# A change to a kernel

A Trainium2 kernel in Tile for eight cores. Each change is traced through the code before it is run; then its result is given, and at the end why.

## The inputs

From the reference program:

~~~python
kernel_name = 'mk_seq_postln_d1_jaxref_r8_30e129'
~~~

The reference program's inputs, by name, type and shape, before any split over the cores:

~~~text
L0_attn_x: bfloat16 [16, 512, 128]
L0_attn_w_qkv: bfloat16 [128, 384]
L0_attn_b_qkv: bfloat16 [384]
L0_attn_w_proj: bfloat16 [128, 128]
L0_attn_b_proj: bfloat16 [128]
L0_ffn_attn_nw: bfloat16 [128]
L0_ffn_attn_nb: bfloat16 [128]
L0_ffn_wg: bfloat16 [128, 8]
L0_ffn_inter_w: bfloat16 [8, 128, 512]
L0_ffn_inter_b: bfloat16 [8, 512]
L0_ffn_output_w: bfloat16 [8, 512, 128]
L0_ffn_output_b: bfloat16 [8, 128]
L0_ffn_res_inter_w: bfloat16 [128, 512]
L0_ffn_res_inter_b: bfloat16 [512]
L0_ffn_res_output_w: bfloat16 [512, 128]
L0_ffn_res_output_b: bfloat16 [128]
L0_ffn_res_coef: bfloat16 [128, 2]
~~~

## The kernel

This version passes the check below. Lines that stand in the diff are not repeated here, as marked.

~~~python
# ... lines 1 to 3 stand in the diff
    PhysicalAddress,
    get_dma_mask_from_physical,
    logical_to_physical_core_id,
)
F32 = mybir.dt.float32
BF = mybir.dt.bfloat16
F16 = mybir.dt.float16
I32 = mybir.dt.int32
ALU = mybir.AluOpType
AF = mybir.ActivationFunctionType
AX = mybir.AxisListType
NE = 8
NB = 15
ND = NB - NE
SL = NB * 64
CAP = 1024
ISQ = 128.0 ** -0.5
GROUP = [list(range(8))]
def input_shard_spec():
    return {"L0_attn_x": (("core_a", "core_b", "hbm"), None, None)}
def kernel(tc, ins, outs):
    nc = tc.nc
    V, S, G, PE, SP = nc.vector, nc.scalar, nc.gpsimd, nc.tensor, nc.sync
    out = outs[0]
    x = ins["L0_attn_x"]
    pid = nc.vector.partition_id()
    from contextlib import ExitStack
# ... lines 31 to 50 stand in the diff
        wpj = ct([128, 128], BF, "wpj")
        S.dma_start(out=wpj[:], in_=ins["L0_attn_w_proj"][:, :])
# ... lines 53 to 190 stand in the diff
                        PE.matmul(pa[:, i, 0:129], lhsT=pT[:, k, j * 128:(j + 1) * 128], rhs=v16[:, k],
                                  start=(k == 0), stop=(k == 3))
# ... lines 193 to 229 stand in the diff
            V.tensor_copy(L[:], pl[:])
            L8 = L[:, :, 0:8]
            m8 = wt([128, 4], F32, "m8")
            V.tensor_reduce(m8[:], L8, axis=AX.X, op=ALU.max)
            m8b = m8[:].unsqueeze(2).to_broadcast([128, 4, 8])
            er = erank[:].unsqueeze(1).to_broadcast([128, 4, 8])
            t1 = wt([128, 4, 8], F32, "t1")
            V.tensor_tensor(t1[:], L8, m8b, op=ALU.is_equal)
            V.tensor_tensor(t1[:], t1[:], er, op=ALU.mult)
            ix = wt([128, 4], F32, "ix")
# ... lines 240 to 320 stand in the diff
                    PE.matmul(pr[:, j], lhsT=hr[:, c, j * 128:(j + 1) * 128], rhs=rw2[:, c], start=False, stop=(c == 3))
            t = wt([128, 4, 128], F32, "tmix")
            for j in range(4):
                V.scalar_tensor_tensor(t[:, j], pr[:, j], st["c0"][:, j:j + 1], st["xd"][:, j], op0=ALU.mult, op1=ALU.add)
# ... lines 325 to 368 stand in the diff
                if g == 0:
                    V.tensor_copy(eo[:, 0:4], pe[:])
                else:
                    V.tensor_copy(eo[:, 4:7], pe[:, 0:3])
                    V.tensor_copy(eo[0:64, 7], pe[0:64, 3])
            st["eo"] = eo
        def combine(b, off):
            st = state[b]
            mask, C, eo = st["mask"], st["C"], st["eo"]
            t6 = wt([128, 4, 8], F32, "t6")
            V.tensor_tensor(t6[:], mask[:], off.unsqueeze(1).to_broadcast([128, 4, 8]), op=ALU.mult)
            gl = wt([128, 4], F32, "gl")
            V.tensor_reduce(gl[:], t6[:], axis=AX.X, op=ALU.add)
# ... lines 382 to 388 stand in the diff
            for j in range(4):
                for s in range(8):
                    n = 128 if s < 7 else 64
                    PE.matmul(pm[:, j], lhsT=C[0:n, s, j * 128:(j + 1) * 128], rhs=eo[0:n, s], start=(s == 0), stop=(s == 7))
            for j in range(4):
                V.scalar_tensor_tensor(o[:, j], pm[:, j], cm[:, j:j + 1], st["t"][:, j], op0=ALU.mult, op1=ALU.add)
                V.bn_stats(bst[:, j], o[:, j])
                V.bn_aggr(mv[:, j], bst[:, j])
            vv = wt([128, 4], F32, "vv2")
            V.tensor_scalar(vv[:], mv[:, :, 1], 1e-5, None, op0=ALU.add)
            rr = wt([128, 4], F32, "rr2")
            G.tensor_tensor(rr[:], vv[:], mhalf[:, 0:4], op=ALU.pow)
            o16 = ct([128, 4, 128], BF, f"o16_{b}")
            for j in range(4):
                V.tensor_scalar(o16[:, j], o[:, j], mv[:, j, 0:1], rr[:, j:j + 1], op0=ALU.subtract, op1=ALU.mult)
            st["o16"] = o16
        def send(b, cc):
            o16 = state[b]["o16"][:].rearrange("p j d -> p (j d)")
            for arm in tc.SwitchCoreId([mybir.EngineType.Pool, mybir.EngineType.SP], n=128):
                r = arm.logical % 8
                base = arm.logical - r
                if r == 0:
                    srcs = 0
                    for k in range(1, 8):
                        src = logical_to_physical_core_id(base + k, arm.node_id_4)
                        srcs += get_dma_mask_from_physical(src, int(arm) % 128).bit_count()
                    cc.wait_inc(cc.sems[1 + b], srcs, acquire=[recv[:, :, b]])
                    SP.dma_start(out=out[b].rearrange("(p f) d -> p (f d)", p=128), in_=o16)
                    SP.dma_start(
                        out=out.rearrange("(r b) (p f) d -> b p r (f d)", b=2, p=128)[b][:, 1:8],
                        in_=recv[:, :, b])
                else:
                    dst = logical_to_physical_core_id(base, arm.node_id_4)
                    pa = PhysicalAddress.from_phys(dst, node_id=arm.node_id_4)
# ... lines 423 to 435 stand in the diff
            sel = wt([16, 8, NE], F32, "sel")
# ... lines 437 to 443 stand in the diff
            off1 = wt([128, NE], F32, "off1")
            V.tensor_tensor(off1[:], off0[:], state[0]["cnt"][:], op=ALU.add)
            combine(0, off0[:])
            send(0, cc)
            experts(1)
            combine(1, off1[:])
            send(1, cc)
~~~

## The check

Each version is built for the chip and then run in the instruction-level simulator with its race detector on. The run must end, and the outputs must be finite and agree with the reference within bounds. A version can fail by a data race, a semaphore race, a deadlock, NaN or inf, wrong values, a read of memory that it has not written, or a refusal by the build. The simulator fills memory that was never written with NaN and refuses most reads of bytes that still belong to an earlier tile. Tile gives a tile its slot at its first write; tiles of one tag take their slots in the order in which the code first writes them, while other ready work may be reordered; a deadlock over slots is found when the kernel is built.

## Change 1, to the kernel above

~~~diff
--- before.py
+++ after.py
@@ -1,3 +1,4 @@
+import math
 import concourse.tile as tile
 from concourse import bass, mybir
 from concourse.libnrt import (
@@ -31,20 +32,17 @@
     with ExitStack() as es:
         cp = es.enter_context(tc.tile_pool(name="const", bufs=1))
         wp = es.enter_context(tc.tile_pool(name="work", bufs=2))
-        pp = es.enter_context(tc.psum_pool(name="ps", bufs=8))
+        pp = es.enter_context(tc.psum_pool(name="ps", bufs=4))
         def ct(shape, dt, name):
             return cp.tile(shape, dt, name=name)
         def wt(shape, dt, name, bufs=None):
             return wp.tile(shape, dt, name=name)
-        def ps(shape=(128, 512), dt=F32):
-            return pp.tile(list(shape), dt, name="ps")
+        def ps(b, shape=(128, 512), dt=F32):
+            return pp.tile(list(shape), dt, name=f"ps{b}")
         cnt_mine = ct([16, NE], F32, "cnt_mine")
         cnt_all = ct([16, 8, NE], F32, "cnt_all")
         recv = ct([128, 7, 2, 512], BF, "recv")
-        xb = []
-        for b in range(2):
-            t = ct([128, 4, 128], BF, f"xb{b}")
-            xb.append(t)
+        xb = [ct([128, 4, 128], BF, f"xb{b}") for b in range(2)]
         SP.dma_start(out=xb[0][:], in_=x[0].rearrange("(p j) d -> p j d", j=4))
         wqkv = ct([128, 384], BF, "wqkv")
         S.dma_start(out=wqkv[:], in_=ins["L0_attn_w_qkv"][:, :])
@@ -53,138 +51,140 @@
         bcol = ct([128, 3], BF, "bcol")
         SP.dma_start(out=bcol[:], in_=ins["L0_attn_b_qkv"].rearrange("(c p) -> p c", p=128))
         bprow = ct([1, 128], BF, "bprow")
-        SP.dma_start(out=bprow[:], in_=ins["L0_attn_b_proj"].rearrange("(o d) -> o d", o=1))
+        S.dma_start(out=bprow[:], in_=ins["L0_attn_b_proj"].rearrange("(o d) -> o d", o=1))
         SP.dma_start(out=xb[1][:], in_=x[1].rearrange("(p j) d -> p j d", j=4))
         ncol = ct([128, 6], BF, "ncol")
-        G.dma_start(out=ncol[:, 0:1], in_=ins["L0_ffn_attn_nw"].rearrange("(p o) -> p o", o=1))
-        G.dma_start(out=ncol[:, 1:2], in_=ins["L0_ffn_attn_nb"].rearrange("(p o) -> p o", o=1))
-        G.dma_start(out=ncol[:, 2:6], in_=ins["L0_ffn_res_inter_b"].rearrange("(c p) -> p c", p=128))
         wgc = ct([128, 10], BF, "wgc")
-        G.dma_start(out=wgc[:, 0:8], in_=ins["L0_ffn_wg"][:, :])
-        G.dma_start(out=wgc[:, 8:10], in_=ins["L0_ffn_res_coef"][:, :])
-        rw1 = ct([128, 512], BF, "rw1")
-        SP.dma_start(out=rw1[:], in_=ins["L0_ffn_res_inter_w"][:, :])
-        rw2 = ct([128, 4, 128], BF, "rw2")
-        SP.dma_start(out=rw2[:], in_=ins["L0_ffn_res_output_w"].rearrange("(c p) m -> p c m", p=128))
-        rb2 = ct([1, 128], BF, "rb2")
-        SP.dma_start(out=rb2[:], in_=ins["L0_ffn_res_output_b"].rearrange("(o d) -> o d", o=1))
-        w1 = ct([128, NE * 512], BF, "w1")
-        w1v = w1[:].rearrange("m (e i) -> m e i", e=NE)
-        SP.dma_start(out=w1v, in_=ins["L0_ffn_inter_w"].rearrange("e m i -> m e i"))
-        w2 = ct([128, NE * 512], BF, "w2")
-        w2v = w2[:].rearrange("p (e c m) -> p e c m", e=NE, c=4)
+        SP.dma_start(out=wgc[:, 0:8], in_=ins["L0_ffn_wg"][:, :])
+        SP.dma_start(out=wgc[:, 8:10], in_=ins["L0_ffn_res_coef"][:, :])
+        SP.dma_start(out=ncol[:, 0:1], in_=ins["L0_ffn_attn_nw"].rearrange("(p o) -> p o", o=1))
+        SP.dma_start(out=ncol[:, 1:2], in_=ins["L0_ffn_attn_nb"].rearrange("(p o) -> p o", o=1))
+        SP.dma_start(out=ncol[:, 2:6], in_=ins["L0_ffn_res_inter_b"].rearrange("(c p) -> p c", p=128))
+        W = ct([128, NE, 1024], BF, "W")
+        SP.dma_start(out=W[:, :, 0:512], in_=ins["L0_ffn_inter_w"].rearrange("e m i -> m e i"))
         for e in range(NE):
-            SP.dma_start(out=w2v[:, e], in_=ins["L0_ffn_output_w"][e].rearrange("(c p) m -> p c m", p=128))
-        b1 = ct([8, 512], BF, "b1")
-        SP.dma_start(out=b1[:], in_=ins["L0_ffn_inter_b"][:, :])
-        b2 = ct([8, 128], BF, "b2")
-        SP.dma_start(out=b2[:], in_=ins["L0_ffn_output_b"][:, :])
-        ident32 = ct([128, 128], F32, "ident32")
-        G.memset(ident32[:], 0.0)
-        G.affine_select(out=ident32[:], in_=ident32[:], pattern=[[-1, 128]], compare_op=ALU.not_equal,
-                        fill=1.0, base=0, channel_multiplier=1)
-        identbf = ct([128, 128], BF, "identbf")
-        V.tensor_copy(identbf[:], ident32[:])
-        ident16 = ct([128, 128], F16, "ident16")
-        V.tensor_copy(ident16[:], ident32[:])
+            SP.dma_start(out=W[:, e, 512:1024].rearrange("p (c m) -> p c m", c=4),
+                         in_=ins["L0_ffn_output_w"][e].rearrange("(c p) m -> p c m", p=128))
+        Wf = W[:].rearrange("p e i -> p (e i)")
         onesbf = ct([128, 128], BF, "onesbf")
         V.memset(onesbf[:], 1.0)
-        ones16 = ct([128, 128], F16, "ones16")
-        V.memset(ones16[:], 1.0)
+        identbf = ct([128, 128], BF, "identbf")
+        G.affine_select(out=identbf[:], in_=onesbf[:], pattern=[[1, 128]], compare_op=ALU.is_equal,
+                        fill=0.0, base=0, channel_multiplier=-1)
+        ident32 = ct([128, 128], F32, "ident32")
+        V.tensor_copy(ident32[:], identbf[:])
+        ident16 = ct([128, 128], F16, "ident16")
+        V.tensor_copy(ident16[:], identbf[:])
         ones32 = ct([16, 128], F32, "ones32")
         V.memset(ones32[:], 1.0 / 16.0)
+        epsc = ct([128, 3], F32, "epsc")
+        V.memset(epsc[:, 0:1], 1e-5)
+        V.memset(epsc[:, 1:2], 1e-17)
+        V.memset(epsc[:, 2:3], math.log(2.0))
+        ones8 = ct([128, NE], F32, "ones8")
+        V.memset(ones8[:], 1.0)
+        m64 = ct([128, NE], F32, "m64")
+        V.memset(m64[:], -64.0)
+        erank = ct([128, NE], F32, "erank")
+        G.iota(erank[:], pattern=[[-1, NE]], base=NE, channel_multiplier=0, allow_small_or_imprecise_dtypes=True)
         lstrict = ct([128, 128], BF, "lstrict")
         G.affine_select(out=lstrict[:], in_=onesbf[:], pattern=[[1, 128]], compare_op=ALU.is_gt,
                         fill=0.0, base=0, channel_multiplier=-1)
         lincl = ct([128, 128], BF, "lincl")
         G.affine_select(out=lincl[:], in_=onesbf[:], pattern=[[1, 128]], compare_op=ALU.is_ge,
                         fill=0.0, base=0, channel_multiplier=-1)
+        def late_setup():
+            nonlocal iota_s, sidx, kend, e64, pidx, mhalf, rtab, rw1, rw2, rb2, b1, b2
+            G.dma_start(out=rw1[:], in_=ins["L0_ffn_res_inter_w"][:, :])
+            G.dma_start(out=rw2[:], in_=ins["L0_ffn_res_output_w"].rearrange("(c p) m -> p c m", p=128))
+            G.iota(e64[:], pattern=[[64, NE]], base=0, channel_multiplier=0, allow_small_or_imprecise_dtypes=True)
+            G.iota(kend[:], pattern=[[64, ND], [-64, NE]], base=448 - 64, channel_multiplier=0,
+                   allow_small_or_imprecise_dtypes=True)
+            G.iota(pidx[:], pattern=[[0, 1]], base=0, channel_multiplier=1, allow_small_or_imprecise_dtypes=True)
+            G.iota(iota_s[:], pattern=[[1, SL]], base=0, channel_multiplier=0, allow_small_or_imprecise_dtypes=True)
+            G.iota(sidx[:], pattern=[[128, 8]], base=0, channel_multiplier=1, allow_small_or_imprecise_dtypes=True)
+            G.dma_start(out=rb2[:], in_=ins["L0_ffn_res_output_b"].rearrange("(o d) -> o d", o=1))
+            G.dma_start(out=b1[:], in_=ins["L0_ffn_inter_b"][:, :])
+            G.dma_start(out=b2[:], in_=ins["L0_ffn_output_b"][:, :])
+            G.memset(mhalf[:], -0.5)
+            G.memset(rtab[:, 0:8], 1.0)
+            G.memset(rtab[:, 8:16], 0.0)
+        rw1 = ct([128, 512], BF, "rw1")
+        rw2 = ct([128, 4, 128], BF, "rw2")
+        rb2 = ct([1, 128], BF, "rb2")
+        b1 = ct([8, 512], BF, "b1")
+        b2 = ct([8, 128], BF, "b2")
         iota_s = ct([128, SL], F16, "iota_s")
-        G.iota(iota_s[:], pattern=[[1, SL]], base=0, channel_multiplier=0, allow_small_or_imprecise_dtypes=True)
         sidx = ct([128, 8], F32, "sidx")
-        G.iota(sidx[:], pattern=[[128, 8]], base=0, channel_multiplier=1, allow_small_or_imprecise_dtypes=True)
-        k64 = ct([128, ND, NE], F32, "k64")
-        G.iota(k64[:], pattern=[[64, ND], [0, NE]], base=0, channel_multiplier=0, allow_small_or_imprecise_dtypes=True)
+        kend = ct([128, ND, NE], F32, "kend")
         e64 = ct([128, NE], F32, "e64")
-        G.iota(e64[:], pattern=[[64, NE]], base=0, channel_multiplier=0, allow_small_or_imprecise_dtypes=True)
-        p64 = ct([128, NE], F32, "p64")
-        G.iota(p64[:], pattern=[[-64, NE]], base=448, channel_multiplier=0, allow_small_or_imprecise_dtypes=True)
-        erank = ct([128, NE], F32, "erank")
-        G.iota(erank[:], pattern=[[-1, NE]], base=NE, channel_multiplier=0, allow_small_or_imprecise_dtypes=True)
         pidx = ct([8, 1], F32, "pidx")
-        G.iota(pidx[:], pattern=[[0, 1]], base=0, channel_multiplier=1, allow_small_or_imprecise_dtypes=True)
         mhalf = ct([128, 8], F32, "mhalf")
-        G.memset(mhalf[:], -0.5)
         rtab = ct([16, 16], F32, "rtab")
-        G.memset(rtab[:, 0:8], 1.0)
-        G.memset(rtab[:, 8:16], 0.0)
-        ones8 = ct([128, NE], F32, "ones8")
-        V.memset(ones8[:], 1.0)
         ncf = ct([128, 6], F32, "ncf")
-        V.tensor_copy(ncf[:], ncol[:])
         nw, nb = ncf[:, 0:1], ncf[:, 1:2]
         wg32 = ct([128, 10], F32, "wg32")
-        V.tensor_copy(wg32[:], wgc[:])
         bcf = ct([128, 3], F32, "bcf")
-        V.tensor_copy(bcf[:], bcol[:])
+        S.preload_act_table_set("natural_log_exp_and_others")
         wT = ct([128, 3, 128], BF, "wT")
-        p0 = ps((128, 3, 128), BF)
+        p0 = ps(1, (128, 3, 128), BF)
         for i in range(3):
             PE.transpose(p0[:, i], wqkv[:, i * 128:(i + 1) * 128], identbf[:])
         V.tensor_copy(wT[:], p0[:])
-        p1 = ps((128, 512))
+        p1 = ps(1, (128, 512))
         PE.matmul(p1[:, 0:128], lhsT=wT[:, 0], rhs=wT[:, 1], start=True, stop=True)
         PE.matmul(p1[:, 128:256], lhsT=wT[:, 2], rhs=wpj[:], start=True, stop=True)
-        PE.matmul(p1[:, 256:257], lhsT=wT[:, 1], rhs=bcol[:, 0:1], start=True, stop=True)
-        bvb = ct([128, 128], BF, "bvb")
-        V.tensor_scalar(bvb[:], onesbf[:], bcf[:, 2:3], None, op0=ALU.mult)
-        PE.matmul(p1[:, 384:512], lhsT=bvb[:], rhs=wpj[:], start=True, stop=False)
-        PE.matmul(p1[:, 384:512], lhsT=onesbf[0:1, :], rhs=bprow[:], start=False, stop=True)
         mq16 = ct([128, 128], F16, "mq16")
+        wvp16 = ct([128, 128], F16, "wvp16")
+        cb = ct([128, 1], F32, "cb")
+        cvb = ct([128, 128], F32, "cvb")
         V.tensor_copy(mq16[:], p1[:, 0:128])
-        wvp16 = ct([128, 128], F16, "wvp16")
         S.copy(wvp16[:], p1[:, 128:256])
-        cb = ct([128, 1], F32, "cb")
-        V.tensor_copy(cb[:], p1[:, 256:257])
-        cvb = ct([128, 128], F32, "cvb")
-        V.tensor_copy(cvb[:], p1[:, 384:512])
+        p2 = ps(1, (128, 512))
+        PE.matmul(p2[:, 256:257], lhsT=wT[:, 1], rhs=bcol[:, 0:1], start=True, stop=True)
+        V.tensor_copy(cb[:], p2[:, 256:257])
+        PE.matmul(p2[:, 384:512], lhsT=bcol[:, 2:3].to_broadcast([128, 128]), rhs=wpj[:], start=True, stop=False)
+        PE.matmul(p2[:, 384:512], lhsT=onesbf[0:1, :], rhs=bprow[:], start=False, stop=True)
+        V.tensor_copy(cvb[:], p2[:, 384:512])
         state = [dict(), dict()]
         def attention(b):
             st = state[b]
             xT = wt([128, 512], F16, "xT")
-            pt = ps((128, 512), BF)
+            pt = ps(b, (128, 512), BF)
             for j in range(4):
                 PE.transpose(pt[:, j * 128:(j + 1) * 128], xb[b][:, j], identbf[:])
             V.tensor_copy(xT[:], pt[:])
             g16 = wt([128, 512], F16, "g16")
-            pg = ps()
+            pg = ps(b)
             PE.matmul(pg[:], lhsT=mq16[:], rhs=xT[:], start=True, stop=True)
             S.activation(g16[:], pg[:], AF.Identity, bias=cb[:])
+            xcv = wt([128, 4, 128], F32, "xcv")
+            G.tensor_tensor(xcv[:], xb[b][:], cvb[:].unsqueeze(1).to_broadcast([128, 4, 128]), op=ALU.add)
+            nmax = wt([128, 4], BF, "nmax")
+            for q in range(4):
+                pq = ps(b)
+                PE.matmul(pq[:], lhsT=g16[:, q * 128:(q + 1) * 128], rhs=xT[:], start=True, stop=True)
+                V.tensor_reduce(nmax[:, q:q + 1], pq[:], axis=AX.X, op=ALU.max, negate=True)
             v16 = wt([128, 4, 129], F16, "v16")
             V.memset(v16[:, :, 128:129], 1.0)
-            pv = ps((128, 4, 128))
+            pv = ps(b, (128, 4, 128))
             for k in range(4):
                 PE.matmul(pv[:, k], lhsT=xT[:, k * 128:(k + 1) * 128], rhs=wvp16[:], start=True, stop=True)
-            V.tensor_tensor(v16[:, :, 0:128], pv[:], cvb[:].unsqueeze(1).to_broadcast([128, 4, 128]), op=ALU.add)
-            nmax = wt([128, 4], F32, "nmax")
-            dg = wt([128, 4, 128], BF, "dg")
-            for q in range(4):
-                pq = ps()
-                PE.matmul(pq[:], lhsT=g16[:, q * 128:(q + 1) * 128], rhs=xT[:], start=True, stop=True)
-                V.tensor_reduce(nmax[:, q:q + 1], pq[:], axis=AX.X, op=ALU.max, negate=True)
-                V.tensor_scalar(dg[:, q], identbf[:], nmax[:, q:q + 1], None, op0=ALU.mult)
+            S.copy(v16[:, :, 0:128], pv[:])
             pT = wt([128, 4, 512], F16, "pT")
             for k in range(4):
-                pk = ps()
+                pk = ps(b)
                 PE.matmul(pk[:], lhsT=xT[:, k * 128:(k + 1) * 128], rhs=g16[:], start=True, stop=False)
-                PE.matmul(pk[:], lhsT=onesbf[:], rhs=dg[:].rearrange("p j d -> p (j d)"), start=False, stop=True)
+                for q in range(4):
+                    PE.matmul(pk[:, q * 128:(q + 1) * 128], lhsT=nmax[:, q:q + 1].to_broadcast([128, 128]),
+                              rhs=identbf[:], start=False, stop=(q == 3))
                 S.activation(pT[:, k], pk[:], AF.Exp, scale=ISQ)
             y = wt([128, 4, 128], F32, "y")
             rs = wt([128, 4], F32, "rs")
             bst = wt([128, 4, 6], F32, "bst")
             mv = wt([128, 4, 2], F32, "mv")
             for h in range(2):
-                pa = ps((128, 2, 256))
+                pa = ps(b, (128, 2, 256))
                 for i in range(2):
                     j = 2 * h + i
                     for k in range(4):
@@ -193,37 +193,41 @@
                 V.reciprocal(rs[:, 2 * h:2 * h + 2], pa[:, :, 128])
                 for i in range(2):
                     j = 2 * h + i
-                    V.scalar_tensor_tensor(y[:, j], pa[:, i, 0:128], rs[:, j:j + 1], xb[b][:, j],
+                    V.scalar_tensor_tensor(y[:, j], pa[:, i, 0:128], rs[:, j:j + 1], xcv[:, j],
                                            op0=ALU.mult, op1=ALU.add)
                     V.bn_stats(bst[:, j], y[:, j])
                     V.bn_aggr(mv[:, j], bst[:, j])
-            vv = wt([128, 2, 4], F32, "vv")
-            V.tensor_scalar(vv[:, 0], mv[:, :, 1], 1e-5, None, op0=ALU.add)
-            V.tensor_scalar(vv[:, 1], mv[:, :, 1], 1e-17, None, op0=ALU.add)
-            rr = wt([128, 2, 4], F32, "rr")
-            G.tensor_tensor(rr[:], vv[:], mhalf[:].rearrange("p (a j) -> p a j", a=2), op=ALU.pow)
+            lv = wt([128, 2, 4], F32, "lv")
+            rr = wt([128, 4], F32, "rr")
             r2 = wt([128, 4], F32, "r2")
-            G.tensor_scalar(r2[:], rr[:, 0], 2.0, None, op0=ALU.mult)
+            S.activation(lv[:, 0], mv[:, :, 1], AF.Ln, bias=epsc[:, 1:2])
+            S.activation(rr[:], lv[:, 0], AF.Exp, scale=-0.5)
+            nmr = wt([128, 4], F32, "nmr")
+            V.scalar_tensor_tensor(nmr[:], mv[:, :, 0], -1.0, rr[:], op0=ALU.mult, op1=ALU.mult)
             z = wt([128, 4, 128], F32, "z")
             z16 = wt([128, 4, 128], BF, "z16")
             xd = wt([128, 4, 128], F32, "x1d")
-            for j in range(4):
-                V.tensor_scalar(z[:, j], y[:, j], mv[:, j, 0:1], rr[:, 1, j:j + 1], op0=ALU.subtract, op1=ALU.mult)
-                G.tensor_scalar(xd[:, j], y[:, j], mv[:, j, 0:1], r2[:, j:j + 1], op0=ALU.subtract, op1=ALU.mult)
+            for j in (0, 1):
+                V.tensor_scalar(z[:, j], y[:, j], mv[:, j, 0:1], rr[:, j:j + 1], op0=ALU.subtract, op1=ALU.mult)
+            for j in (2, 3):
+                S.activation(z[:, j], y[:, j], AF.Identity, bias=nmr[:, j:j + 1], scale=rr[:, j:j + 1])
             G.tensor_copy(z16[:], z[:])
-            pz = ps((128, 4, 128))
+            pz = ps(b, (128, 4, 128))
             for j in range(4):
                 PE.transpose(pz[:, j], z[:, j], ident32[:])
             aT32 = wt([128, 512], F32, "aT32")
             aT16 = wt([128, 512], BF, "aT16")
-            pzf = pz[:].rearrange("p j t -> p (j t)")
-            S.activation(aT32[:], pzf, AF.Identity, bias=nb, scale=nw)
-            V.tensor_scalar(aT16[:], pzf, nw, nb, op0=ALU.mult, op1=ALU.add)
+            S.activation(aT32[:], pz[:].rearrange("p j t -> p (j t)"), AF.Identity, bias=nb, scale=nw)
+            G.tensor_copy(aT16[:], aT32[:])
+            S.activation(lv[:, 1], mv[:, :, 1], AF.Ln, bias=epsc[:, 0:1])
+            S.activation(r2[:], lv[:, 1], AF.Exp, scale=-0.5, bias=epsc[:, 2:3])
+            for j in range(4):
+                G.tensor_scalar(xd[:, j], y[:, j], mv[:, j, 0:1], r2[:, j:j + 1], op0=ALU.subtract, op1=ALU.mult)
             st.update(z16=z16, xd=xd, aT32=aT32, aT16=aT16)
         def routing(b):
             st = state[b]
             aT32 = st["aT32"]
-            pl = ps((128, 4, 10))
+            pl = ps(b, (128, 4, 10))
             for j in range(4):
                 PE.matmul(pl[:, j], lhsT=aT32[:, j * 128:(j + 1) * 128], rhs=wg32[:], start=True, stop=True)
             L = wt([128, 4, 10], F32, "L")
@@ -240,81 +244,90 @@
             V.tensor_reduce(ix[:], t1[:], axis=AX.X, op=ALU.max)
             mask = wt([128, 4, 8], BF, "mask")
             V.tensor_tensor(mask[:], er, ix[:].unsqueeze(2).to_broadcast([128, 4, 8]), op=ALU.is_equal)
-            pc = ps((128, 5, 8))
+            pc = ps(b, (128, 5, 8))
+            for ji in range(4):
+                PE.matmul(pc[:, 4], lhsT=onesbf[:], rhs=mask[:, ji], start=(ji == 0), stop=(ji == 3))
             for jo in range(4):
                 for ji in range(4):
                     PE.matmul(pc[:, jo], lhsT=(lincl if ji < jo else lstrict)[:], rhs=mask[:, ji],
                               start=(ji == 0), stop=(ji == 3))
-            for ji in range(4):
-                PE.matmul(pc[:, 4], lhsT=onesbf[:], rhs=mask[:, ji], start=(ji == 0), stop=(ji == 3))
             loc = pc[:, 0:4]
-            cnt = wt([128, NE], F32, "cnt")
-            V.tensor_copy(cnt[:], pc[:, 4])
+            em = wt([128, 4], F32, "em")
+            V.tensor_scalar(em[:], ix[:], -64.0, 512.0, op0=ALU.mult, op1=ALU.add)
             pad = wt([128, NE], I32, "pad")
-            V.tensor_scalar(pad[:], cnt[:], -1.0, 63.0, op0=ALU.add, op1=ALU.max)
+            V.tensor_scalar(pad[:], pc[:, 4], -1.0, 63.0, op0=ALU.add, op1=ALU.max)
             V.tensor_scalar(pad[:], pad[:], -64, None, op0=ALU.bitwise_and)
-            oend = wt([128, NE], F32, "oend")
-            V.tensor_tensor_scan(oend[:], ones8[:], pad[:], 0.0, op0=ALU.mult, op1=ALU.add)
-            dd = wt([128, NE], F32, "dd")
-            V.tensor_tensor(dd[:], oend[:], pad[:], op=ALU.subtract)
-            V.tensor_tensor(dd[:], dd[:], p64[:], op=ALU.add)
-            bc = lambda t: t[:].unsqueeze(1).to_broadcast([128, 4, 8])
-            t2 = wt([128, 4, 8], F32, "t2")
-            V.scalar_tensor_tensor(t2[:], loc, 64.0, bc(dd), op0=ALU.is_ge, op1=ALU.mult)
-            V.tensor_tensor(t2[:], t2[:], loc, op=ALU.add)
-            V.tensor_tensor(t2[:], t2[:], bc(e64), op=ALU.add)
-            V.tensor_tensor(t2[:], t2[:], mask[:], op=ALU.mult)
-            pos = wt([128, 4], F32, "pos")
-            V.tensor_reduce(pos[:], t2[:], axis=AX.X, op=ALU.add)
+            dd = wt([128, NE + 1], F32, "dd")
+            V.memset(dd[:, 0:1], 448.0)
+            V.tensor_tensor_scan(dd[:, 1:NE + 1], m64[:], pad[:], 448.0, op0=ALU.add, op1=ALU.add)
+            bc = lambda t: t.unsqueeze(1).to_broadcast([128, 4, 8])
             t3 = wt([128, 4, 8], F32, "t3")
             V.tensor_tensor(t3[:], mask[:], loc, op=ALU.mult)
             rank = wt([128, 4], F32, "rank")
             V.tensor_reduce(rank[:], t3[:], axis=AX.X, op=ALU.add)
+            t2 = wt([128, 4, 8], F32, "t2")
+            V.tensor_tensor(t2[:], mask[:], bc(dd[:, 0:NE]), op=ALU.mult)
+            dm = wt([128, 4], F32, "dm")
+            V.tensor_reduce(dm[:], t2[:], axis=AX.X, op=ALU.add)
+            V.tensor_tensor(em[:], em[:], rank[:], op=ALU.add)
+            pos = wt([128, 4], F32, "pos")
+            V.scalar_tensor_tensor(pos[:], rank[:], 64.0, dm[:], op0=ALU.is_ge, op1=ALU.mult)
+            V.tensor_tensor(pos[:], pos[:], em[:], op=ALU.add)
+            pos16 = wt([128, 4], F16, "pos16")
+            V.tensor_copy(pos16[:], pos[:])
             cmp = wt([128, ND, NE], F32, "cmp")
-            V.tensor_tensor(cmp[:], k64[:], oend[:].unsqueeze(1).to_broadcast([128, ND, NE]), op=ALU.is_ge)
+            V.tensor_tensor(cmp[:], kend[:], dd[:, 1:NE + 1].unsqueeze(1).to_broadcast([128, ND, NE]), op=ALU.is_ge)
             ebs = wt([128, ND], F32, "ebs")
             V.tensor_reduce(ebs[:], cmp[:], axis=AX.X, op=ALU.add)
             ebi = wt([1, 8], I32, "ebi")
             V.tensor_scalar(ebi[:, 0:ND], ebs[0:1, :], 7.0, None, op0=ALU.min)
+            wov = wt([128, ND, 1024], BF, "wov")
+            for k in range(ND):
+                reg = SP.value_load(ebi[0:1, k:k + 1], min_val=0, max_val=7)
+                SP.dma_start(out=wov[:, k], in_=Wf[:, bass.ds(reg * 1024, 1024)])
+            P = wt([128, 4, SL], BF, "P")
+            for j in range(4):
+                V.tensor_scalar(P[:, j], iota_s[:], pos[:, j:j + 1], None, op0=ALU.is_equal)
+            pb = ps(b)
+            for j in range(4):
+                PE.matmul(pb[:, j * 128:(j + 1) * 128], lhsT=pos16[:, j:j + 1].to_broadcast([128, 128]),
+                          rhs=ident16[:], start=True, stop=True)
+            posb = wt([128, 512], F16, "posb")
+            S.copy(posb[:], pb[:])
             e1 = wt([8, NB], BF, "e1")
-            V.tensor_copy(e1[:, 0:8], ident32[0:8, 0:8])
+            V.tensor_copy(e1[:, 0:8], identbf[0:8, 0:8])
             V.tensor_scalar(ebs[0:8, :], ebs[0:8, :], 7.0, None, op0=ALU.min)
             V.tensor_scalar(e1[:, 8:NB], ebs[0:8, :], pidx[:], None, op0=ALU.is_equal)
-            P = wt([128, 4, SL], BF, "P")
-            dgp = wt([128, 4, 128], F16, "dgp")
-            for j in range(4):
-                V.tensor_scalar(P[:, j], iota_s[:], pos[:, j:j + 1], None, op0=ALU.is_equal)
-                V.tensor_scalar(dgp[:, j], ident16[:], pos[:, j:j + 1], None, op0=ALU.mult)
-            pb = ps()
-            PE.matmul(pb[:], lhsT=ones16[:], rhs=dgp[:].rearrange("p j d -> p (j d)"), start=True, stop=True)
-            posb = wt([128, 512], F16, "posb")
-            S.copy(posb[:], pb[:])
+            cnt = wt([128, NE], F32, "cnt")
+            V.tensor_copy(cnt[:], pc[:, 4])
+            sub = wt([128, 4, 10], F32, "sub")
+            V.tensor_tensor(sub[:, :, 0:8], L8, m8b, op=ALU.subtract)
+            m2 = wt([128, 4], F32, "m2")
+            V.tensor_tensor(m2[:], L[:, :, 8], L[:, :, 9], op=ALU.max)
+            V.tensor_tensor(sub[:, :, 8:10], L[:, :, 8:10], m2[:].unsqueeze(2).to_broadcast([128, 4, 2]),
+                            op=ALU.subtract)
+            last_exp = S.activation(sub[:], sub[:], AF.Exp)
+            gs = wt([128, 2, 4], F32, "gs")
+            V.tensor_reduce(gs[:, 0], sub[:, :, 0:8], axis=AX.X, op=ALU.add)
+            V.tensor_reduce(gs[:, 1], sub[:, :, 8:10], axis=AX.X, op=ALU.add)
+            V.reciprocal(gs[:], gs[:])
+            c0 = wt([128, 4], F32, "c0")
+            V.tensor_tensor(c0[:], sub[:, :, 8], gs[:, 1], op=ALU.mult)
+            c1 = wt([128, 4], F32, "c1")
+            V.tensor_tensor(c1[:], sub[:, :, 9], gs[:, 1], op=ALU.mult)
+            V.tensor_tensor(c1[:], c1[:], gs[:, 0], op=ALU.mult)
             C = wt([128, 8, 512], BF, "C")
             for s in range(8):
-                V.tensor_scalar(C[:, s], posb[:], sidx[:, s:s + 1], None, op0=ALU.is_equal)
-            sub = wt([128, 4, 8], F32, "sub")
-            V.tensor_tensor(sub[:], L8, m8b, op=ALU.subtract)
-            S.activation(sub[:], sub[:], AF.Exp)
-            gs = wt([128, 4], F32, "gs")
-            V.tensor_reduce(gs[:], sub[:], axis=AX.X, op=ALU.add)
-            V.reciprocal(gs[:], gs[:])
-            cc_ = wt([128, 4], F32, "cc_")
-            V.tensor_tensor(cc_[:], L[:, :, 8], L[:, :, 9], op=ALU.subtract)
-            S.activation(cc_[:], cc_[:], AF.Tanh, scale=0.5)
-            c0 = wt([128, 4], F32, "c0")
-            V.tensor_scalar(c0[:], cc_[:], 0.5, 0.5, op0=ALU.mult, op1=ALU.add)
-            c1 = wt([128, 4], F32, "c1")
-            V.tensor_scalar(c1[:], cc_[:], -0.5, 0.5, op0=ALU.mult, op1=ALU.add)
-            V.tensor_tensor(c1[:], c1[:], gs[:], op=ALU.mult)
-            st.update(mask=mask, cnt=cnt, rank=rank, ebi=ebi, e1=e1, P=P, C=C, c0=c0, c1=c1)
+                (G if s in (3, 7) else V).tensor_scalar(C[:, s], posb[:], sidx[:, s:s + 1], None, op0=ALU.is_equal)
+            st.update(mask=mask, cnt=cnt, rank=rank, wov=wov, e1=e1, P=P, C=C, c0=c0, c1=c1, last_exp=last_exp)
         def resmlp(b):
             st = state[b]
             hr = wt([128, 4, 512], BF, "hr")
             for c in range(4):
-                ph = ps()
+                ph = ps(b)
                 PE.matmul(ph[:], lhsT=rw1[:, c * 128:(c + 1) * 128], rhs=st["aT16"][:], start=True, stop=True)
                 S.activation(hr[:, c], ph[:], AF.Gelu_apprx_tanh, bias=ncf[:, 2 + c:3 + c])
-            pr = ps((128, 4, 128))
+            pr = ps(b, (128, 4, 128))
             for j in range(4):
                 PE.matmul(pr[:, j], lhsT=onesbf[0:1, :], rhs=rb2[:], start=True, stop=False)
                 for c in range(4):
@@ -325,44 +338,39 @@
             st["t"] = t
         def experts(b):
             st = state[b]
-            P, e1, ebi = st["P"], st["e1"], st["ebi"]
+            P, e1, wov = st["P"], st["e1"], st["wov"]
             xdT = wt([128, SL], BF, "xdT")
             for lo, hi in ((0, 512), (512, SL)):
-                px = ps()
+                px = ps(b)
                 for j in range(4):
                     PE.matmul(px[:, 0:hi - lo], lhsT=st["z16"][:, j], rhs=P[:, j, lo:hi], start=(j == 0), stop=(j == 3))
-                V.tensor_scalar(xdT[:, lo:hi], px[:, 0:hi - lo], nw, nb, op0=ALU.mult, op1=ALU.add)
-            regs = [PE.value_load(ebi[0:1, k:k + 1], min_val=0, max_val=7) for k in range(ND)]
+                if lo == 0:
+                    S.activation(xdT[:, lo:hi], px[:, 0:hi - lo], AF.Identity, bias=nb, scale=nw)
+                else:
+                    V.tensor_scalar(xdT[:, lo:hi], px[:, 0:hi - lo], nw, nb, op0=ALU.mult, op1=ALU.add)
             eo = wt([128, 8, 128], BF, "eo")
             for g, (k0, k1) in enumerate(((0, NE), (NE, NB))):
                 n = k1 - k0
+                wsrc = W if g == 0 else wov
                 eb = e1[:, k0:k1].unsqueeze(2).to_broadcast([8, n, 64])
                 hT = wt([128, 4, 512], BF, "hT")
                 for c in range(4):
-                    ph = ps()
+                    ph = ps(b)
                     PE.matmul(ph[:, 0:n * 64].rearrange("p (k s) -> p k s", s=64), lhsT=b1[:, c * 128:(c + 1) * 128],
                               rhs=eb, start=True, stop=False)
                     for i in range(n):
-                        if g == 0:
-                            w = w1[:, i * 512 + c * 128:i * 512 + (c + 1) * 128]
-                        else:
-                            w = w1[:, bass.ds(regs[i] * 512 + c * 128, 128)]
-                        PE.matmul(ph[:, i * 64:(i + 1) * 64], lhsT=w, rhs=xdT[:, (k0 + i) * 64:(k0 + i + 1) * 64],
-                                  start=False, stop=(i == n - 1))
+                        PE.matmul(ph[:, i * 64:(i + 1) * 64], lhsT=wsrc[:, i, c * 128:(c + 1) * 128],
+                                  rhs=xdT[:, (k0 + i) * 64:(k0 + i + 1) * 64], start=False, stop=(i == n - 1))
                     S.activation(hT[:, c, 0:n * 64], ph[:, 0:n * 64], AF.Gelu_apprx_tanh)
-                po = ps()
+                po = ps(b)
                 PE.matmul(po[:, 0:n * 64].rearrange("p (k s) -> p k s", s=64), lhsT=b2[:], rhs=eb, start=True, stop=False)
                 for i in range(n):
                     for c in range(4):
-                        if g == 0:
-                            w = w2[:, i * 512 + c * 128:i * 512 + (c + 1) * 128]
-                        else:
-                            w = w2[:, bass.ds(regs[i] * 512 + c * 128, 128)]
-                        PE.matmul(po[:, i * 64:(i + 1) * 64], lhsT=w, rhs=hT[:, c, i * 64:(i + 1) * 64],
-                                  start=False, stop=(i == n - 1 and c == 3))
+                        PE.matmul(po[:, i * 64:(i + 1) * 64], lhsT=wsrc[:, i, 512 + c * 128:640 + c * 128],
+                                  rhs=hT[:, c, i * 64:(i + 1) * 64], start=False, stop=(i == n - 1 and c == 3))
                 eoT = wt([128, 512], BF, "eoT")
                 S.copy(eoT[:, 0:n * 64], po[:, 0:n * 64])
-                pe = ps((128, 4, 128), BF)
+                pe = ps(b, (128, 4, 128), BF)
                 for s in range(4):
                     w_ = min(128, n * 64 - s * 128)
                     PE.transpose(pe[0:w_, s], eoT[:, s * 128:s * 128 + w_], identbf[:])
@@ -382,7 +390,7 @@
             V.tensor_tensor(gl[:], gl[:], st["rank"][:], op=ALU.add)
             cm = wt([128, 4], F32, "cm")
             V.scalar_tensor_tensor(cm[:], gl[:], float(CAP), st["c1"][:], op0=ALU.is_lt, op1=ALU.mult)
-            pm = ps((128, 4, 128))
+            pm = ps(b, (128, 4, 128))
             o = wt([128, 4, 128], F32, "o")
             bst = wt([128, 4, 6], F32, "bst2")
             mv = wt([128, 4, 2], F32, "mv2")
@@ -423,13 +431,19 @@
                     cc.remote_dma(recv[:, r - 1, b], o16, remote_sem=cc.sems[1 + b], pid=pa.pnc, routing_id=pa.rid,
                                   dma_engine_mask=get_dma_mask_from_physical(int(arm) % 128, dst))
         with tc.collective(replica_groups=GROUP, shared_outs=[cnt_all[:], recv[:]], sems=3) as cc:
+            V.tensor_copy(bcf[:], bcol[:])
             attention(0)
+            V.tensor_copy(ncf[:], ncol[:])
+            V.tensor_copy(wg32[:], wgc[:])
+            late_setup()
             routing(0)
             attention(1)
             routing(1)
             V.tensor_tensor(cnt_mine[:], state[0]["cnt"][0:16, :], state[1]["cnt"][0:16, :], op=ALU.add)
             inc = cc.remote_dma_broadcast_einops(cnt_all[:], cnt_mine[:], remote_sem=cc.sems[0], repeat="R p f -> S p R f")
             cc.wait_inc(cc.sems[0], inc, acquire=[cnt_all[:]])
+            with tc.issue_after(state[1]["last_exp"].ins):
+                S.preload_act_table_set("gelu_apprx_tanh_and_others")
             resmlp(0)
             experts(0)
             resmlp(1)
@@ -437,7 +451,7 @@
             V.tensor_tensor(sel[:], cnt_all[:], rtab[:, bass.ds(8 - pid, 8)].unsqueeze(2).to_broadcast([16, 8, NE]), op=ALU.mult)
             pre = wt([16, NE], F32, "pre")
             V.tensor_reduce(pre[:], sel[:].rearrange("p r e -> p e r"), axis=AX.X, op=ALU.add)
-            pf = ps((128, NE))
+            pf = ps(0, (128, NE))
             PE.matmul(pf[:], lhsT=ones32[:], rhs=pre[:], start=True, stop=True)
             off0 = wt([128, NE], F32, "off0")
             V.tensor_copy(off0[:], pf[:])
~~~

### Trace

1. Hunks in order.
- `import math`, used for `math.log(2.0)`.
- PSUM pool goes from `bufs=8` with one tag `ps` to `bufs=4` with tags `ps0`, `ps1`. `xb` becomes a comprehension.
- Setup: `wgc`/`ncol` loads move to SP; `w1`/`w2` merge into `W`; identities are rebuilt; new `epsc`, `m64`, `kend`; most iotas and late loads go into `late_setup()`. The copies into `ncf`, `wg32`, `bcf` are removed from here.
- `p1` is split into `p1`, `p2`; `bvb` is gone.
- `attention`: broadcast `nmax` as lhsT, `xcv`, Ln/Exp rsqrt, ScalarE `z` for j=2,3, `aT16` on GpSimd.
- `routing`: `dd` by scan, `pos16`, `wov` loaded by register-offset DMA, exp for the coefficients.
- `resmlp`, `experts`, `combine`: `ps(b)`; `wsrc` replaces the register matmul operands.
- Collective block: copies of `bcf`, `ncf`, `wg32` and `late_setup()` placed around `attention(0)`; table preload under `issue_after`.

2. PSUM slots. Do two tags of 4 fit 8 banks? The largest tile is [128,512] F32 = 2048 bytes, one bank; `pa` (128,2,256) F32 is 2048 too; the BF tiles are 1024 or 768, padded to one bank. 4 + 4 = 8 banks. Within `attention(0)` the tag `ps0` takes pt, pg, pq0, pq1, then pq2 on pt's slot, which is free once `xT` is copied. In `routing`, `pl`, `pc`, `pb` are three tiles; `pc` stays live until `cnt`, and nothing in between needs a fifth slot. No cycle shows.

3. `p1`/`p2` and the accumulation bits. In `p2`, column 256 has `start=True, stop=True`, then 384:512 starts, then accumulates with `start=False`. The Trainium skill's PSUM page says a first matmul clears bits and not data, so column 256 keeps its value. The 384:512 pair runs consecutively with no other start between. The sum is bv·wpj plus bproj on every row, as before. This closes.

4. `pk` group. `PE.matmul(pk[:], ..., start=True, stop=False)` sets all 512 columns; the four matmuls then add into columns q*128 with `start=False`. Is the added row right? out[m,n] = sum over p of nmax[p,q]·ident[p,n] = nmax[n,q], the same term that ones·diag gave. `nmax` is BF now, but the same rounded shift enters numerator and row sum, so it cancels. Operands are both BF. This closes.

5. Bias of v moved to `xcv`. `v16` now holds x·Wvp without `cvb`, and `xcv = xb + cvb`. The softmax rows sum to 1 after `rs`, so cvb added once is equal. `xcv` is written on GpSimd from SBUF operands only, before `y` reads it. Legal.

6. Rsqrt. lv0 = ln(var+1e-17), rr = exp(-0.5·lv0). r2 = exp(-0.5·ln(var+1e-5) + ln 2) = 2·rsqrt. `epsc` columns 0, 1, 2 are memset in setup before any use. `nmr` = -mean·rr, so Identity(rr·y + nmr) equals (y-mean)·rr. This closes.

7. Routing arithmetic. `m64` = -64, initial 448: dd[1] = 448-64+pad0, dd[e+1] = 384-64e+oend[e], dd[8] = -64+oend[7]. `kend` = 384+64k-64e, so `kend >= dd[e+1]` is 64k >= oend[e], for k = 0, 3 and 6 alike. ix = 8-e gives em = 512-64(8-e) = 64e. pos = em + rank + (rank>=64)·dm with dm = 448-64e+oend-pad, the old formula. `pos16` holds integers below 960, exact in F16. The tail needs `kend`, `iota_s`, `sidx` and `pidx`, all written by `late_setup()`, which is called before `routing(0)`.

8. `late_setup` names. `nonlocal` on names assigned further down in `kernel` is legal Python, and the call comes after those `ct` lines. `mhalf` is read only in `combine`, `rtab` in `sel`, `rw1`/`rw2`/`rb2` in `resmlp`, `b1`/`b2` in `experts`; all later in code order.

9. The moved small copies: who writes each before its first read?
- `bcf`: copied before `attention(0)`; no printed new line reads it.
- `wg32`: copied after `attention(0)`; first read is in `routing(0)`, `rhs=wg32[:]`. Fine.
- `ncf`: `ncf = ct([128, 6], F32, "ncf")` then `nw, nb = ncf[:, 0:1], ncf[:, 1:2]`. The setup copy is a minus line. The only write is `V.tensor_copy(ncf[:], ncol[:])`, standing after `attention(0)`.
Does `attention(0)` read it? Its body has `S.activation(aT32[:], pz[:].rearrange("p j t -> p (j t)"), AF.Identity, bias=nb, scale=nw)`. So bias column 1 and scale column 0 are read in the first call while no line has written `ncf`.

10. Can the scheduler save that read? Dependencies are tracked in traced order: the read is recorded first, so the later copy is ordered after it as a write after a read. Reordering of ready work cannot put the copy in front. `ncol` is filled by DMA early, but it is a different tile. The pool is `bufs=1` with a tile under its own name, so no earlier content stands in its place. Also, at the read `ncf` has no written bytes of its own. The second call, `attention(1)`, would be fine. The read is met on every schedule.

11. Remaining places. `wov` is [128,7,1024] BF, 14336 bytes twice; `W` is 16384 bytes, as `w1` plus `w2` were; register reg*1024 with reg ≤ 7 ends at 8192, the width of `Wf`. `wsrc[:, i, 512 + c*128:640 + c*128]` ends at 1024 for c=3. For g=1, i runs to 6, inside ND=7. `preload_act_table_set` sits behind `last_exp` on ScalarE. `C` for s=3,7 on GpSimd reads only SBUF, `posb` and `sidx`. None of these fails.

12. Weighing. The arithmetic, banks and indices close. The read of `nw` and `nb` in `attention(0)` precedes the only write of `ncf`, with certainty and early in the program. The likely report is a read of a tile never written, at build or in the simulator; NaN in `aT32` would be the other face of the same fault. The forecast is a failure by reading unwritten memory.

Verdict before the run: it reads memory that it has not written, or goes out of bounds (chance of passing: 4 in 100).

### Result

The version read memory that it had not written, or went out of bounds.

~~~text
concourse.bass_interp.WorkerFailure: Worker process crashed during simulation: 1 (exit code 1), 2 (exit code 1), 3 (exit code 1), 4 (exit code 1), 5 (exit code 1), 6 (exit code 1), 7 (exit code 1), 8 (exit code 1)
Worker 1 raised RuntimeError: Attempt to read data for sbuf tensor ncf_173 (id: 41) accessed memory that's uninitialized
(The other workers' errors are in this exception's `raised`, and on stderr.)
~~~

## Trying a fix

Step 9 found this fault. The message's uninitialized sbuf tensor `ncf_173` is the `ncf` behind `nb` and `nw` in `attention(0)`. The repair has to supply its copy before `attention(0)` reads them in code order. `wg32` is first read in `routing(0)`, so its copy can stay.

~~~diff
--- before.py
+++ after.py
@@ -433,6 +433,6 @@
         with tc.collective(replica_groups=GROUP, shared_outs=[cnt_all[:], recv[:]], sems=3) as cc:
             V.tensor_copy(bcf[:], bcol[:])
+            V.tensor_copy(ncf[:], ncol[:])
             attention(0)
-            V.tensor_copy(ncf[:], ncol[:])
             V.tensor_copy(wg32[:], wgc[:])
             late_setup()
~~~

The copy writes all six columns of `ncf` before `attention(0)` reads two, and the three loads fill all of `ncol` first, so the read has a writer. No tile, slot or semaphore count is added. The remaining risk is a second fault, hidden because the first run stopped early: the routing scan, the register-offset load into `wov`, or the space total. The trace's arithmetic for the first two closes, so a pass is likely. Chance of passing: 88 in 100.

The patched version passed the check.

The run confirms that moving the `ncf` copy ahead of `attention(0)` suffices in the simulator; the patched version was not run on a chip. The patch cures the fault and keeps the rest of the change. It gives up only the late place of this one copy. The space total, which the try named as a hidden risk, was not one: the first run failed in the simulator, so the build had already placed its tiles. The copy's old place in setup, beside `nw, nb`, would serve too.

## Why change 1 failed

The deciding rule is Tile's tracking of accesses in the order in which the code is traced: a write placed later can only be ordered behind an earlier read. Before the change, the copy in setup stood ahead of every call and protected the same `bias=nb, scale=nw`. A chip would be harmed too (not run): `aT32` and `aT16` of the first batch would be scaled and shifted by whatever SBUF held.

The trace in hindsight. The forecast before the change's run was right. Steps 9 and 10 decide the case, and both hold. Recounted: 4 + 4 = 8 banks; dd[8] = 448 - 512 + oend[7] = -64 + oend[7]; 7·1024·2 = 14336 bytes for each slot of `wov`; 8·1024·2 = 16384 for `W`; 7·1024 + 1024 = 8192. The result settles the doubt in step 12: the simulator refused the read, so no NaN was reported. Step 2's slots, step 7's arithmetic and step 11's register bounds are supported by the patched version, which keeps those lines and passed, though no run tested them alone. Step 11's preload order is supported for the simulator only.

To carry over. When a setup write is moved past a function call, follow every alias of that tile (here `nw` and `nb`) into the call's body and check that the first read still comes after the write in code order.
